# A change to a kernel

A Trainium2 kernel in Tile for eight cores. Each change is traced through the code before it is run; then its result is given, and at the end why.

## The inputs

From the reference program:

~~~python
kernel_name = 'mk_seq_postln_d1_jaxref_r4_790da4'
~~~

The reference program's inputs, by name, type and shape, before any split over the cores:

~~~text
L0_attn_x: bfloat16 [2, 2048, 256]
L0_attn_norm_w: bfloat16 [256]
L0_attn_norm_b: bfloat16 [256]
L0_attn_in_proj_w: bfloat16 [1024, 256]
L0_attn_conv_w: bfloat16 [512, 1, 4]
L0_attn_conv_b: bfloat16 [512]
L0_attn_x_proj_w: bfloat16 [33, 512]
L0_attn_dt_w: bfloat16 [512, 1]
L0_attn_dt_b: bfloat16 [512]
L0_attn_A_log: bfloat16 [512, 16]
L0_attn_D_skip: bfloat16 [512]
L0_attn_out_proj_w: bfloat16 [256, 512]
L0_ffn_router_w: bfloat16 [256, 8]
L0_ffn_router_b: bfloat16 [8]
L0_ffn_w1: bfloat16 [8, 256, 1024]
L0_ffn_b1: bfloat16 [8, 1024]
L0_ffn_w2: bfloat16 [8, 1024, 256]
L0_ffn_b2: bfloat16 [8, 256]
~~~

## The kernel

This version passes the check below.

~~~python
import numpy as np
import ml_dtypes
from concourse import mybir
import concourse.bass as bass
F = mybir.dt.float32
B = mybir.dt.bfloat16
A = mybir.ActivationFunctionType
O = mybir.AluOpType
ALL = [list(range(8))]
NP = 4
T = 128
CAP = 640
NE = 8
def input_shard_spec():
    return {}
def _consts():
    ident = np.eye(128, dtype=np.float32)
    tri = np.triu(np.ones((128, 128), np.float32))
    red = np.zeros((128, 8, 192), np.float32)
    for i in range(8):
        for dd in range(8):
            red[dd * 16:dd * 16 + 16, i, 64 + 8 * i + dd] = 1
    ind = np.zeros((128, 4, 128), np.float32)
    for q in range(4):
        ind[q, q, :] = 1
    ones = np.ones((128, 128), np.float32)
    one32 = np.zeros((128, 128), np.float32)
    one32[32] = 1
    c = np.concatenate([ident, 2 * ident, tri, ones, red.reshape(128, -1), ind.reshape(128, -1), one32], 1)
    return c.astype(ml_dtypes.bfloat16)
def _percore():
    t = np.zeros((8, 128, 160), np.float32)
    for r in range(8):
        t[r, :, 0] = 1.0 if r > 0 else 0.0
        for q in range(r):
            t[r, q, 32:160] = 1.0
    return t.astype(ml_dtypes.bfloat16)
def kernel(tc, ins, outs):
    nc = tc.nc
    v, s, g, pe = nc.vector, nc.scalar, nc.gpsimd, nc.tensor
    I = {k[3:] if k.startswith("L0_") else k: a[tuple(slice(None) for _ in a.shape)] for k, a in ins.items()}
    pid = nc.sync.partition_id()
    cdram = nc.inline_tensor(_consts(), name="ctab")
    pdram = nc.inline_tensor(_percore(), name="ptab")
    from contextlib import ExitStack
    with ExitStack() as st:
        cp = st.enter_context(tc.sbuf_pool(name="const", bufs=1))
        wk = st.enter_context(tc.sbuf_pool(name="work", bufs=2))
        sc = st.enter_context(tc.sbuf_pool(name="scan", bufs=3))
        pc3 = st.enter_context(tc.sbuf_pool(name="piece", bufs=4))
        tp = st.enter_context(tc.sbuf_pool(name="tmp", bufs=1))
        ps_gen = st.enter_context(tc.psum_pool(name="psg", bufs=6))
        ps_y = st.enter_context(tc.psum_pool(name="psy", bufs=1))
        ps_o = st.enter_context(tc.psum_pool(name="pso", bufs=1))
        with tc.manual_schedule(engines={mybir.EngineType.Activation}):
            _body(tc, nc, I, outs, pid, cdram, pdram, cp, wk, sc, pc3, tp, ps_gen, ps_y, ps_o)
def _body(tc, nc, I, outs, pid, cdram, pdram, cp, wk, sc, pc3, tp, ps_gen, ps_y, ps_o):
    v, s, g, pe = nc.vector, nc.scalar, nc.gpsimd, nc.tensor
    def setE():
        s.preload_act_table_set("natural_log_exp_and_others")
    def setG():
        s.preload_act_table_set("gelu_and_others")
    setE()
    xf = I["attn_x"].flatten_outer_dims()
    xv = xf.rearrange("(p r t) d -> p r t d", p=NP, r=8)
    ct = cp.tile([128, 4 * 128 + 1536 + 512 + 128], B, name="ct")
    ident, ident2, tri, ones = (ct[:, k * 128:(k + 1) * 128] for k in range(4))
    red = ct[:, 512:2048].rearrange("p (i c) -> p i c", i=8)
    ind = ct[:, 2048:2560].rearrange("p (q c) -> p q c", q=4)
    one32 = ct[:, 2560:2688]
    x_sb = cp.tile([128, NP, 256], B, name="x_sb")
    xh_sb = cp.tile([NP * 3, 256], B, name="xh_sb")
    vb = cp.tile([128, 16], B, name="vb")
    cw_b = cp.tile([128, 4, 4], B, name="cw_b")
    cbr = cp.tile([1, 512], B, name="cbr")
    dtr = cp.tile([1, 2, 512], B, name="dtr")
    al_b = cp.tile([128, 4, 2], B, name="al_b")
    pt = cp.tile([128, 160], B, name="pt")
    wi_n = wk.tile([128, 8, 256], B, name="wi_n", tag="oa", bufs=1)
    xw_n = wk.tile([33, 512], B, name="xw_n", tag="dl")
    wo_n = [wk.tile([128, 4, 128], B, name="wo_n", tag="hs", bufs=6) for _ in range(2)]
    wiv = I["attn_in_proj_w"].rearrange("(a p) d -> p a d", p=128)
    nc.scalar.dma_start(ct[:, :128], cdram[:, :128])
    nc.scalar.dma_start(wi_n[:, :4], wiv[:, :4])
    nc.sync.dma_start(x_sb[:, 0, :], xv[0, bass.ds(pid, 1), :, :].rearrange("o t d -> t (o d)"))
    nc.scalar.dma_start(vb[:, 0:2], I["attn_norm_w"].rearrange("(k p) -> p k", p=128))
    nc.scalar.dma_start(vb[:, 2:4], I["attn_norm_b"].rearrange("(k p) -> p k", p=128))
    nc.scalar.dma_start(cw_b[:], I["attn_conv_w"].rearrange("(a p) o k -> p a (o k)", p=128))
    prev = (pid + 7) % 8
    nc.sync.dma_start(xh_sb[0:3, :], xv[0, bass.ds(prev, 1), 125:128, :].rearrange("o t d -> (o t) d"))
    for p in range(1, NP):
        nc.sync.dma_start(xh_sb[3 * p:3 * p + 3, :], xf[bass.ds(pid * 128 + (p * 1024 - 3), 3), :])
    nc.sync.dma_start(x_sb[:, 1:, :], xv[1:, bass.ds(pid, 1), :, :].rearrange("p o t d -> t (p o) d"))
    nc.sync.dma_start(pt[:], pdram[bass.ds(pid, 1), :, :].rearrange("o p c -> p (o c)"))
    nc.scalar.dma_start(ct[:, 128:512], cdram[:, 128:512])
    nc.scalar.dma_start(wi_n[:, 4:], wiv[:, 4:])
    nc.scalar.dma_start(cbr[:], I["attn_conv_b"].rearrange("(o c) -> o c", o=1))
    nc.scalar.dma_start(xw_n[:], I["attn_x_proj_w"])
    g.dma_start(dtr[:, 0, :], I["attn_dt_w"].rearrange("c o -> o c"))
    g.dma_start(dtr[:, 1, :], I["attn_dt_b"].rearrange("(o c) -> o c", o=1))
    g.dma_start(vb[:, 4:8], I["attn_D_skip"].rearrange("(k p) -> p k", p=128))
    al = I["attn_A_log"].rearrange("(a s b d) n -> s (d n) a b", a=4, s=8, b=2)
    for b in range(2):
        nc.sync.dma_start(al_b[:, :, b], al[bass.ds(pid, 1), :, :, b].rearrange("o p a -> p (o a)"))
    nc.sync.dma_start(ct[:, 512:2048], cdram[:, 512:2048])
    g.dma_start(ct[:, 2048:], cdram[:, 2048:])
    for b in range(2):
        g.dma_start(wo_n[b][:], I["attn_out_proj_w"][b * 128:(b + 1) * 128, :].rearrange("p (a c) -> p a c", a=4))
    rw = cp.tile([128, 2, NE], B, name="rw")
    g.dma_start(rw[:], I["ffn_router_w"].rearrange("(k p) e -> p k e", p=128))
    rb = cp.tile([1, NE], B, name="rb")
    g.dma_start(rb[:], I["ffn_router_b"].rearrange("(o e) -> o e", o=1))
    bb = cp.tile([128, 2048], B, name="bb")
    g.memset(bb[:], 0.0)
    b1 = bb[:].rearrange("q (e h m) -> q e h m", e=NE, h=2)
    b2 = bb[:].rearrange("q (e d) -> q e d", e=NE)
    g.dma_start(b1[0:4], I["ffn_b1"].rearrange("e (h q m) -> q e h m", h=2, q=4))
    g.dma_start(b2[32:33], I["ffn_b2"].rearrange("(o e) d -> o e d", o=1))
    w1 = cp.tile([128, NE, 2, 1024], B, name="w1")
    w2 = cp.tile([128, NE, 8, 256], B, name="w2")
    pmask = pt[:, 0:1]
    ltsel = pt[:8, 32:160]
    def load_weights(c):
        e, w = 2 * (c % 4), c // 4
        if w == 0:
            nc.scalar.dma_start(w1[:, e:e + 2].rearrange("p e k h -> p (e k) h"),
                                I["ffn_w1"][e:e + 2].rearrange("e (k p) h -> p (e k) h", p=128))
        else:
            nc.scalar.dma_start(w2[:, e:e + 2].rearrange("p e q d -> p (e q) d"),
                                I["ffn_w2"][e:e + 2].rearrange("e (q p) d -> p (e q) d", p=128))
    eps = cp.tile([128, 1], F, name="eps")
    v.memset(eps[:], 1e-5)
    def tr_ps(shape):
        return ps_gen.tile(shape, B, name="g")
    def layer_stats(dst, src, P):
        st6 = wk.tile([P, 6], F, name="st6")
        v.bn_stats(st6[:], src)
        v.bn_aggr(dst, st6[:])
    mv = cp.tile([128, NP + 1, 2], F, name="mv")
    rs = cp.tile([128, NP + 1], F, name="rs")
    v.memset(mv[:], 1.0)
    layer_stats(mv[:, 0, :], x_sb[:, 0, :], 128)
    layer_stats(mv[:NP * 3, NP, :], xh_sb[:], NP * 3)
    s.activation(rs[:, 0:1], mv[:, 0, 1:2], A.Ln, bias=eps[:])
    s.activation(rs[:, 0:1], rs[:, 0:1], A.Exp, scale=-0.5)
    for p in range(1, NP):
        layer_stats(mv[:, p, :], x_sb[:, p, :], 128)
    s.activation(rs[:, 1:], mv[:, 1:, 1], A.Ln, bias=eps[:])
    s.activation(rs[:, 1:], rs[:, 1:], A.Exp, scale=-0.5)
    vf = cp.tile([128, 4], F, name="vf")
    v.tensor_copy(vf[:], vb[:, 0:4])
    nw, nb = vf[:, 0:2], vf[:, 2:4]
    xnh = cp.tile([NP * 3, 256], B, name="xnh")
    hT = cp.tile([128, 2, NP * 3], B, name="hT")
    def halo():
        v.tensor_scalar(xnh[:], xh_sb[:], mv[:NP * 3, NP, 0:1], rs[:NP * 3, NP:NP + 1], O.subtract, O.mult)
        ph = tr_ps([128, 2, 16])
        for k in range(2):
            pe.transpose(ph[:, k, :NP * 3], xnh[:, k * 128:(k + 1) * 128], ident[:NP * 3, :NP * 3])
        for k in range(2):
            v.tensor_scalar(hT[:, k, :], ph[:, k, :NP * 3], nw[:, k:k + 1], nb[:, k:k + 1], O.mult, O.add)
        for p in (0, 2):
            v.tensor_tensor(hT[:, :, 3 * p:3 * p + 3], hT[:, :, 3 * p:3 * p + 3], pmask[:, :, None].broadcast_to([128, 2, 3]), O.mult)
    PIECE = [dict() for _ in range(NP)]
    def preA(p):
        d = PIECE[p]
        xn = wk.tile([128, 256], B, name="xn")
        v.tensor_scalar(xn[:], x_sb[:, p, :], mv[:, p, 0:1], rs[:, p:p + 1], O.subtract, O.mult)
        pw = tr_ps([128, 2, 128])
        for k in range(2):
            pe.transpose(pw[:, k, :], xn[:, k * 128:(k + 1) * 128], ident)
        xT = wk.tile([128, 2, 131], B, name="xT")
        for k in range(2):
            s.activation(xT[:, k, 3:131], pw[:, k, :], A.Identity, bias=nb[:, k:k + 1], scale=nw[:, k:k + 1])
        yield
        v.tensor_copy(xT[:, :, 0:3], hT[:, :, 3 * p:3 * p + 3])
        xi = wk.tile([128, 4, 131], B, name="xi")
        for a2 in range(2):
            pi = ps_gen.tile([128, 2, 131], F, name="g")
            for b in range(2):
                a = 2 * a2 + b
                for k in range(2):
                    pe.matmul(pi[:, b], wiT[:, k, a * 128:(a + 1) * 128], xT[:, k], start=(b == 0 and k == 0), stop=(b == 1 and k == 1))
            s.activation(xi[:, 2 * a2:2 * a2 + 2], pi[:], A.Copy)
        yield
        pcv = ps_gen.tile([128, 4, 128], F, name="g")
        for a in range(4):
            pe.matmul(pcv[:, a], cbr[:, a * 128:(a + 1) * 128], ones[0:1, :], start=a == 0, stop=False)
            for k in range(4):
                pe.matmul(pcv[:, a], diag[:, 4 * a + k, :], xi[:, a, k:k + 128], start=False, stop=(a == 3 and k == 3))
        th = wk.tile([128, 4, 128], B, name="th")
        s.activation(th[:], pcv[:], A.Tanh)
        xc = wk.tile([128, 4, 128], B, name="xc")
        v.scalar_tensor_tensor(xc[:], th[:], 1.0, pcv[:], O.add, O.mult)
        yield
        pz = ps_gen.tile([128, 4, 128], F, name="g")
        for a in range(4):
            for k in range(2):
                pe.matmul(pz[:, a], wiT[:, k, 512 + a * 128:512 + (a + 1) * 128], xT[:, k, 3:131], start=(a == 0 and k == 0), stop=(a == 3 and k == 1))
        thz = wk.tile([128, 4, 128], B, name="thz", tag="th")
        s.activation(thz[:], pz[:], A.Tanh)
        sz = pc3.tile([128, 4, 128], B, name="sz")
        v.scalar_tensor_tensor(sz[:], thz[:], 1.0, pz[:], O.add, O.mult)
        yield
        px0 = ps_gen.tile([1, 128], F, name="g")
        for a in range(4):
            pe.matmul(px0[:], xwT[:, a, 0:1], xc[:, a], start=a == 0, stop=a == 3)
        xr = wk.tile([1, 128], B, name="xr")
        v.tensor_copy(xr[:], px0[:])
        bc = wk.tile([128, 2, 128], B, name="bc")
        pb = ps_gen.tile([128, 2, 128], F, name="g")
        for w in range(2):
            for a in range(4):
                pe.matmul(pb[:, w], wx[:, a, w, :], xc[:, a], start=(w == 0 and a == 0), stop=(w == 1 and a == 3))
        v.tensor_copy(bc[:], pb[:])
        d.update(xc=xc, xr=xr, bc=bc, sz=sz)
    early = [preA(0), preA(1)]
    setG()
    next(early[0])
    halo()
    next(early[1])
    wiT = cp.tile([128, 2, 1024], B, name="wiT")
    for hh in range(2):
        for k in range(2):
            pw = tr_ps([128, 4, 128])
            for a in range(4):
                pe.transpose(pw[:, a, :], wi_n[:, hh * 4 + a, k * 128:(k + 1) * 128], ident)
            v.tensor_scalar(wiT[:, k, hh * 512:(hh + 1) * 512], pw[:].rearrange("p a c -> p (a c)"), 1.0 if hh == 0 else 0.5, None, O.mult)
    v.tensor_scalar(cw_b[:], cw_b[:], 0.5, None, O.mult)
    diag = cp.tile([128, 16, 128], B, name="diag")
    v.tensor_tensor(diag[:], ident[:, None, :].broadcast_to([128, 16, 128]),
                    cw_b[:].rearrange("p a k -> p (a k)")[:, :, None].broadcast_to([128, 16, 128]), O.mult)
    v.tensor_scalar(cbr[:], cbr[:], 0.5, None, O.mult)
    xwT = cp.tile([128, 4, 33], B, name="xwT")
    px = tr_ps([128, 4, 64])
    for a in range(4):
        pe.transpose(px[:, a, :33], xw_n[:, a * 128:(a + 1) * 128], ident[:33, :33])
    v.tensor_copy(xwT[:], px[:, :, :33])
    wx = cp.tile([128, 4, 2, 128], B, name="wx")
    for q in range(2):
        for a in range(4):
            g.tensor_copy(wx[:, a, q, :].rearrange("p (d n) -> p d n", d=8),
                          xwT[:, a, None, 1 + 16 * q:17 + 16 * q].broadcast_to([128, 8, 16]))
    An = cp.tile([128, 8], F, name="An")
    woT = cp.tile([128, 4, 256], B, name="woT")
    def late_prep():
        s.activation(An[:], al_b[:].rearrange("p a b -> p (a b)"), A.Exp)
        v.tensor_scalar(An[:], An[:], -1.0, None, O.mult)
        for b in range(2):
            pw = tr_ps([128, 4, 128])
            for a in range(4):
                pe.transpose(pw[:, a, :], wo_n[b][:, a, :], ident)
            v.tensor_copy(woT[:, :, b * 128:(b + 1) * 128], pw[:])
    def preB(p):
        d = PIECE[p]
        xc, xr, bc = d["xc"], d["xr"], d["bc"]
        pv = ps_gen.tile([128, 4, 128], F, name="g")
        for a in range(4):
            pe.matmul(pv[:, a], dtr[:, 0, a * 128:(a + 1) * 128], xr[:], start=a == 0, stop=False)
            pe.matmul(pv[:, a], dtr[:, 1, a * 128:(a + 1) * 128], ones[0:1, :], start=False, stop=a == 3)
        ex = wk.tile([128, 4, 128], F, name="ex", bufs=1)
        s.activation(ex[:], pv[:], A.Abs)
        s.activation(ex[:], ex[:], A.Exp, scale=-1.0)
        s.activation(ex[:], ex[:], A.Ln, bias=1.0)
        dl = wk.tile([128, 4, 128], B, name="dl")
        v.scalar_tensor_tensor(dl[:], pv[:], 0.0, ex[:], O.max, O.add)
        dxs = wk.tile([128, 4, 128], B, name="dxs")
        v.tensor_tensor(dxs[:], dl[:], xc[:], O.mult)
        bca = pc3.tile([128, 8, 2, 128], B, name="bca", bufs=3)
        dla = pc3.tile([64, 8, 128], B, name="dla", bufs=2)
        dxa = pc3.tile([64, 8, 128], B, name="dxa", bufs=2)
        with tc.collective(replica_groups=ALL, shared_outs=[bca[:], dla[:], dxa[:]], sems=3) as cc:
            i0 = cc.remote_dma_broadcast_einops(bca[:].rearrange("p r q t -> p r (q t)"), bc[:].rearrange("p q t -> p (q t)"),
                                                remote_sem=cc.sems[0], repeat="R p f -> S p R f")
            pat = dict(rearrange="R (S j) a f -> S (a j) R f", sizes={"S": 8, "j": 16})
            i1 = cc.remote_dma_broadcast_einops(dla[:], dl[:], remote_sem=cc.sems[1], **pat)
            i2 = cc.remote_dma_broadcast_einops(dxa[:], dxs[:], remote_sem=cc.sems[2], **pat)
            cc.wait_inc(cc.sems[0], i0, acquire=[bca[:]])
            cc.wait_inc(cc.sems[1], i1, acquire=[dla[:]])
            cc.wait_inc(cc.sems[2], i2, acquire=[dxa[:]])
        xcD = pc3.tile([128, 4, 128], B, name="xcD")
        g.tensor_tensor(xcD[:], xc[:], vb[:, 4:8, None].broadcast_to([128, 4, 128]), O.mult)
        d.update(bca=bca, dla=dla, dxa=dxa, xcD=xcD)
    def scanE(p):
        d = PIECE[p]
        d["da"], d["b"] = [], []
        for i in range(8):
            dx = sc.tile([128, 8, 128], B, name="dx")
            nc.sync.dma_start(dx[:].rearrange("p r t -> p (r t)"),
                              d["dxa"][8 * i:8 * i + 8].rearrange("p r t -> p (r t)")[:, None].broadcast_to([8, 16, 1024]))
            da = sc.tile([128, 1024], B, name="da", bufs=8)
            nc.sync.dma_start(da[:], d["dla"][8 * i:8 * i + 8].rearrange("p r t -> p (r t)")[:, None].broadcast_to([8, 16, 1024]))
            s.activation(da[:], da[:], A.Exp, scale=An[:, i:i + 1])
            if p < 2 and i % 2 == 0:
                load_weights(4 * p + i // 2)
            b = sc.tile([128, 1024], B, name="b")
            eng = g if i % 8 != 7 else v
            eng.tensor_tensor(b[:].rearrange("p (r t) -> p r t", r=8), dx[:], d["bca"][:, :, 0, :], O.mult)
            d["da"].append(da)
            d["b"].append(b)
    hlast = [None] * 8
    def scanD(p):
        d = PIECE[p]
        py = ps_y.tile([128, 8, 64], F, name="py")
        for i in range(8):
            h_ = sc.tile([128, 1024], B, name="h", bufs=2)
            v.tensor_tensor_scan(h_[:], d["da"][i][:], d["b"][i][:], 0.0 if p % 2 == 0 else hlast[i], O.mult, O.add)
            if p % 2 == 0:
                hlast[i] = cp.tile([128, 1], F, name=f"hl{p}_{i}")[:]
                g.tensor_copy(hlast[i], h_[:, 1023:1024])
            hc = sc.tile([128, 8, 128], B, name="hc", bufs=2)
            v.tensor_tensor(hc[:], h_[:].rearrange("p (r t) -> p r t", r=8), d["bca"][:, :, 1, :], O.mult)
            for h in range(2):
                pe.matmul(py[:], red[:, i, 64 - 64 * h:192 - 64 * h], hc[:, :, 64 * h:64 * h + 64], start=(i == 0 and h == 0), stop=(i == 7 and h == 1))
        d["py"] = py
    cnts = []
    def post1(p):
        d = PIECE[p]
        ysb = wk.tile([128, 8, 64], B, name="ysb", bufs=1)
        s.activation(ysb[:], d["py"][:], A.Copy)
        ya = wk.tile([128, 8, 64], B, name="ya", bufs=1)
        with tc.collective(replica_groups=ALL, shared_outs=[ya[:]], sems=1) as cc:
            (r0,) = cc.sems
            inc = cc.remote_dma_broadcast_einops(
                ya[:], ysb[:], remote_sem=r0, rearrange="R (c j) S t -> S (R j) c t", sizes={"j": 16})
            cc.wait_inc(r0, inc, acquire=[ya[:]])
        gt = wk.tile([128, 4, 128], B, name="gt")
        for h in range(2):
            v.tensor_tensor(gt[:, :, 64 * h:64 * h + 64], ya[:, 4 * h:4 * h + 4, :], d["xcD"][:, :, 64 * h:64 * h + 64], O.add)
        v.tensor_tensor(gt[:], gt[:], d["sz"][:], O.mult)
        pa = ps_gen.tile([128, 256], F, name="g")
        pe.matmul(pa[:], ident2, x_sb[:, p, :], start=True, stop=False)
        for a in range(4):
            pe.matmul(pa[:], gt[:, a, :], woT[:, a, :], start=False, stop=a == 3)
        mvp = wk.tile([128, 2], F, name="mvp")
        layer_stats(mvp[:], pa[:], 128)
        r1 = wk.tile([128, 1], F, name="r1")
        s.activation(r1[:], mvp[:, 1:2], A.Ln, bias=eps[:])
        s.activation(r1[:], r1[:], A.Exp, scale=-0.5)
        x1 = wk.tile([128, 256], B, name="x1")
        v.tensor_scalar(x1[:], pa[:], mvp[:, 0:1], r1[:], O.subtract, O.mult)
        pw = tr_ps([128, 2, 128])
        for k in range(2):
            pe.transpose(pw[:, k, :], x1[:, k * 128:(k + 1) * 128], ident)
        x1T = wk.tile([128, 2, 128], B, name="x1T")
        v.tensor_copy(x1T[:], pw[:])
        pl_ = ps_gen.tile([128, NE], F, name="g")
        pe.matmul(pl_[:], ones[0:1, :], rb[:], start=True, stop=False)
        for k in range(2):
            pe.matmul(pl_[:], x1T[:, k, :], rw[:, k, :], start=False, stop=k == 1)
        lg = wk.tile([128, NE], F, name="lg")
        v.tensor_copy(lg[:], pl_[:])
        m8 = wk.tile([128, 8], F, name="m8")
        v.max(m8[:], lg[:])
        mk = wk.tile([128, NE], B, name="mk")
        v.tensor_scalar(mk[:], lg[:], m8[:, 1:2], None, O.is_ge)
        pcn = ps_gen.tile([1, NE], F, name="g")
        pe.matmul(pcn[:], ones[:, 0:1], mk[:], start=True, stop=True)
        cn = wk.tile([1, NE], B, name="cn")
        v.tensor_copy(cn[:], pcn[:])
        ca = cp.tile([8, NE], B, name=f"ca{p}")
        with tc.collective(replica_groups=ALL, shared_outs=[ca[:]], sems=1) as cc:
            (r0,) = cc.sems
            inc = cc.remote_dma_broadcast_einops(ca[:], cn[:], remote_sem=r0, repeat="R o e -> S (R o) e")
            cc.wait_inc(r0, inc, acquire=[ca[:]])
        cnts.append(ca)
        nm = wk.tile([128, 1], F, name="nm")
        v.tensor_scalar(nm[:], m8[:, 0:1], -1.0, None, O.mult)
        sm = wk.tile([128, 1], F, name="sm")
        ge = wk.tile([128, NE], F, name="ge")
        s.activation(ge[:], lg[:], A.Exp, bias=nm[:], accum_out=sm[:])
        rc = wk.tile([128, 1], F, name="rc")
        v.reciprocal(rc[:], sm[:])
        gm = wk.tile([128, NE], F, name="gm")
        v.scalar_tensor_tensor(gm[:], ge[:], rc[:], mk[:], O.mult, O.mult)
        pp = ps_gen.tile([128, NE], F, name="g")
        pe.matmul(pp[:], tri, mk[:], start=True, stop=False)
        for q in range(p):
            pe.matmul(pp[:], ones[:8, :], cnts[q][:], start=False, stop=False)
        pe.matmul(pp[:], ltsel, ca[:], start=False, stop=True)
        w = wk.tile([128, NE], F, name="w")
        v.scalar_tensor_tensor(w[:], pp[:], CAP + 0.5, gm[:], O.is_lt, O.mult)
        d.update(x1=x1, x1T=x1T, w=w)
    def moeG(p):
        d = PIECE[p]
        d["hs"] = []
        for e in range(NE):
            for h in range(2):
                phh = ps_gen.tile([128, 4, 128], F, name="g")
                pe.matmul(phh[:], b1[:, e, h, :], ind, start=True, stop=False)
                for q in range(4):
                    for k in range(2):
                        c = (h * 4 + q) * 128
                        pe.matmul(phh[:, q, :], w1[:, e, k, c:c + 128], d["x1T"][:, k, :], start=False, stop=(q == 3 and k == 1))
                hs = wk.tile([128, 4, 128], B, name="hs", bufs=6)
                s.activation(hs[:], phh[:], A.Gelu)
                d["hs"].append(hs)
    def moeE(p):
        d = PIECE[p]
        acc = wk.tile([128, 256], F, name="acc")
        for e in range(NE):
            po = ps_o.tile([128, 256], F, name="po")
            pe.matmul(po[:], one32, b2[:, e, :], start=True, stop=False)
            for h in range(2):
                for q in range(4):
                    pe.matmul(po[:], d["hs"][2 * e + h][:, q, :], w2[:, e, h * 4 + q, :], start=False, stop=(h == 1 and q == 3))
            v.scalar_tensor_tensor(acc[:], po[:], d["w"][:, e:e + 1], d["x1"][:] if e == 0 else acc[:], O.mult, O.add)
        mv2 = wk.tile([128, 2], F, name="mv2")
        layer_stats(mv2[:], acc[:], 128)
        r2 = wk.tile([128, 1], F, name="r2")
        s.activation(r2[:], mv2[:, 1:2], A.Ln, bias=eps[:])
        s.activation(r2[:], r2[:], A.Exp, scale=-0.5)
        ot = wk.tile([128, 256], B, name="ot")
        v.tensor_scalar(ot[:], acc[:], mv2[:, 0:1], r2[:], O.subtract, O.mult)
        oa = wk.tile([128, 8, 256], B, name="oa", bufs=1)
        with tc.collective(replica_groups=ALL, shared_outs=[oa[:]], sems=1) as cc:
            (r0,) = cc.sems
            inc = cc.remote_dma_broadcast_einops(oa[:], ot[:], remote_sem=r0, repeat="R p f -> S p R f")
            cc.wait_inc(r0, inc, acquire=[oa[:]])
        of = outs[0][:, :, :].flatten_outer_dims().rearrange("(p r t) d -> p t r d", p=NP, r=8)
        nc.sync.dma_start(of[p], oa[:])
    def lock(*gens):
        gens = list(gens)
        while gens:
            gens = [q for q in gens if next(q, 0) is None]
    lock(*early)
    setE()
    preB(0)
    preB(1)
    late_prep()
    scanE(0)
    setG()
    lock(preA(2), preA(3))
    setE()
    preB(2)
    preB(3)
    scanD(0)
    scanE(1)
    scanD(1)
    post1(0)
    setG()
    moeG(0)
    setE()
    scanE(2)
    moeE(0)
    scanD(2)
    post1(1)
    setG()
    moeG(1)
    setE()
    scanE(3)
    moeE(1)
    scanD(3)
    post1(2)
    setG()
    moeG(2)
    setE()
    moeE(2)
    post1(3)
    setG()
    moeG(3)
    setE()
    moeE(3)
~~~

## The check

Each version is built for the chip and then run in the instruction-level simulator with its race detector on. The run must end, and the outputs must be finite and agree with the reference within bounds. A version can fail by a data race, a semaphore race, a deadlock, NaN or inf, wrong values, a read of memory that it has not written, or a refusal by the build. The simulator fills memory that was never written with NaN and refuses most reads of bytes that still belong to an earlier tile. Tile gives a tile its slot at its first write; tiles of one tag take their slots in the order in which the code first writes them, while other ready work may be reordered; a deadlock over slots is found when the kernel is built. The race detector takes semaphore waits and drains, with what follows from them, as order. Queue order serves between TensorE's matmuls and transposes, except in the row-tile case below; on another engine it does not order a compute instruction's write after an earlier compute instruction's read, whatever the distance. It also counts as data races, when nothing orders them, two engines on one PSUM bank and 32-partition quadrant, reads included; two matmuls from different row tiles of one tiling mode into one bank and quadrant; and two Pool instructions in which different Q7 cores both read or both write the same 16 partitions, the cores being counted from each operand's start partition. A wait on an engine's compute instruction covers its earlier compute instructions. Most reads of SBUF or PSUM bytes last written under another tensor's name are refused, padding included.

## Change 1, to the kernel above

~~~diff
--- before.py
+++ after.py
@@ -128,6 +128,8 @@
         else:
             nc.scalar.dma_start(w2[:, e:e + 2].rearrange("p e q d -> p (e q) d"),
                                 I["ffn_w2"][e:e + 2].rearrange("e (q p) d -> p (e q) d", p=128))
+    for c in range(3):
+        load_weights(c)
     eps = cp.tile([128, 1], F, name="eps")
     v.memset(eps[:], 1e-5)
     def tr_ps(shape):
@@ -291,8 +293,8 @@
             da = sc.tile([128, 1024], B, name="da", bufs=8)
             nc.sync.dma_start(da[:], d["dla"][8 * i:8 * i + 8].rearrange("p r t -> p (r t)")[:, None].broadcast_to([8, 16, 1024]))
             s.activation(da[:], da[:], A.Exp, scale=An[:, i:i + 1])
-            if p < 2 and i % 2 == 0:
-                load_weights(4 * p + i // 2)
+            if (p == 0 and i == 0) or (p == 1 and i % 2 == 0):
+                load_weights(3 + i // 2 + p)
             b = sc.tile([128, 1024], B, name="b")
             eng = g if i % 8 != 7 else v
             eng.tensor_tensor(b[:].rearrange("p (r t) -> p r t", r=8), dx[:], d["bca"][:, :, 0, :], O.mult)
@@ -317,7 +319,7 @@
     def post1(p):
         d = PIECE[p]
         ysb = wk.tile([128, 8, 64], B, name="ysb", bufs=1)
-        s.activation(ysb[:], d["py"][:], A.Copy)
+        v.tensor_copy(ysb[:], d["py"][:])
         ya = wk.tile([128, 8, 64], B, name="ya", bufs=1)
         with tc.collective(replica_groups=ALL, shared_outs=[ya[:]], sems=1) as cc:
             (r0,) = cc.sems
@@ -364,6 +366,10 @@
             inc = cc.remote_dma_broadcast_einops(ca[:], cn[:], remote_sem=r0, repeat="R o e -> S (R o) e")
             cc.wait_inc(r0, inc, acquire=[ca[:]])
         cnts.append(ca)
+        d.update(x1=x1, x1T=x1T, m8=m8, lg=lg, mk=mk, ca=ca)
+    def post2(p):
+        d = PIECE[p]
+        m8, lg, mk, ca = d["m8"], d["lg"], d["mk"], d["ca"]
         nm = wk.tile([128, 1], F, name="nm")
         v.tensor_scalar(nm[:], m8[:, 0:1], -1.0, None, O.mult)
         sm = wk.tile([128, 1], F, name="sm")
@@ -380,7 +386,7 @@
         pe.matmul(pp[:], ltsel, ca[:], start=False, stop=True)
         w = wk.tile([128, NE], F, name="w")
         v.scalar_tensor_tensor(w[:], pp[:], CAP + 0.5, gm[:], O.is_lt, O.mult)
-        d.update(x1=x1, x1T=x1T, w=w)
+        d.update(w=w)
     def moeG(p):
         d = PIECE[p]
         d["hs"] = []
@@ -429,35 +435,21 @@
     preB(1)
     late_prep()
     scanE(0)
+    scanD(0)
     setG()
     lock(preA(2), preA(3))
     setE()
     preB(2)
     preB(3)
-    scanD(0)
     scanE(1)
-    scanD(1)
-    post1(0)
-    setG()
-    moeG(0)
-    setE()
-    scanE(2)
-    moeE(0)
-    scanD(2)
-    post1(1)
-    setG()
-    moeG(1)
-    setE()
-    scanE(3)
-    moeE(1)
-    scanD(3)
-    post1(2)
-    setG()
-    moeG(2)
-    setE()
-    moeE(2)
-    post1(3)
-    setG()
-    moeG(3)
-    setE()
-    moeE(3)
+    for p in range(NP):
+        post1(p)
+        post2(p)
+        if p + 1 < NP:
+            scanD(p + 1)
+        setG()
+        moeG(p)
+        setE()
+        if p + 2 < NP:
+            scanE(p + 2)
+        moeE(p)
~~~

### Trace

1. Hunks in order.
 - Hunk 1 adds `for c in range(3): load_weights(c)` right after the definition. It touches `w1` and the Activation queue.
 - Hunk 2 replaces the condition and index of `load_weights` in `scanE`. It touches `w1` and `w2`.
 - Hunk 3 moves the `ysb` copy from ScalarE to `v.tensor_copy(ysb[:], d["py"][:])`. It touches the one `psy` buffer and `ysb` (bufs=1).
 - Hunks 4 and 5 split `post1` into `post1` and `post2`, passing `m8`, `lg`, `mk`, `ca` through `d`.
 - Hunk 6 reorders the driver: `scanD(0)` before `preA(2)`/`preA(3)`; then per piece `post1`, `post2`, `scanD(p+1)`, `moeG(p)`, `scanE(p+2)`, `moeE(p)`.

2. Is every weight slice loaded exactly once, before its first read? `e, w = 2 * (c % 4), c // 4`. The early loop gives c=0,1,2, so `w1` e=0..5. In `scanE(0)`, i=0 gives 3+0+0=3, so `w1` e=6,7. In `scanE(1)`, i=0,2,4,6 gives 4,5,6,7, so `w2` e=0..7. Pieces 2 and 3 load nothing. `moeG(0)` and `moeE(0)` come after `scanE(1)` in the code, so all eight loads precede the readers and Tile records the dependence. The coverage is complete.

3. Are the early DMAs legal where they stand? `w1` and `w2` are tiles of `cp` made above the function, and `I["ffn_w1"]` is only read. No earlier tile held the bytes of `w1`. The destination has 128 partitions and a contiguous last dimension of 1024 bf16, so each partition has four runs; descriptor counts stay far below 65,535 per engine. They sit on the Activation queue ahead of `s.activation(rs...)` and wait on no data. That costs time only.

4. Is the new copy legal? The source is [128, 8, 64] fp32, 2 KiB per partition, one PSUM bank. The destination is bf16 in SBUF, the same shape. The Trainium skill's PSUM page lets VectorE read PSUM in any dtype; the 4-byte rule concerns writes to PSUM. There is one PSUM input. The operand is legal.

5. Can the DVE read meet a PE write in that bank? `py` has bufs=1. `scanD(p+1)` writes a new `py` only once the slot of `py(p)` is released, and the release depends on the `ysb` copy. The copy depends on the last matmul of `scanD(p)` (i=7, h=1). Bank sharing is closed by `ps_y` being its own pool with one tile. For `ysb` itself, the second write waits on the broadcast that read the first, which Tile tracks through the collective.

6. Does `post1(p)` always find `py`? `scanD(0)` runs before the loop, `scanD(1)` in trip 0, `scanD(2)` in trip 1, `scanD(3)` in trip 2; trip 3 runs none. Each `scanD(p+1)` needs `d["da"]`, `d["b"]`: `scanE(0)` and `scanE(1)` run before the loop, `scanE(2)` in trip 0 after `scanD(1)`, `scanE(3)` in trip 1 after `scanD(2)`. All keys exist. `hlast` is set by pieces 0 and 2 and used by 1 and 3, in the order 0,1,2,3.

7. Slots of the scan tiles. `da` has 8: `scanE(1)` fills slots released by `scanD(0)`, which now stands earlier in the code; `scanE(2)` follows `scanD(1)`. `b` has 3: in `scanE(1)`, `b[3]` waits for the scan of `b[0]` in `scanD(1)`, which stands after `post1(0)` and `post2(0)`. Does that scan wait on them? It needs `da`, `b`, `hlast[0]` and an `h` slot. For that scan the `h` slot (bufs=2) is released by `scanD(0)`; for later scans of `scanD(1)`, `h` is released by the `hc` product, and `hc` by the matmul into `py(1)`, which needs the `ysb` copy of `post1(0)`. That copy needs only `scanD(0)`. No cycle follows.

8. The narrow place is `preB(3)`. `dla` and `dxa` have bufs=2, so `dxa(3)` waits for the eight `dx` reads of `scanE(1)`. `dx[7]` needs `dx[4]` consumed by `b[4]`, which needs the scan of `b[1]` in `scanD(1)`, which per step 7 needs at most the `ysb` copy. Suppose collectives go out in code order: the `ya` broadcast of `post1(0)` sits behind `preB(3)`. Nothing in `scanD(1)` reads `ya`, so the chain ends. With the copy on DVE it no longer stands behind ACT's fixed order. DVE is not manually scheduled, so ready scans may go ahead of `gt`. `bca` has 3: `bca(3)` waits for `scanD(0)`, which now precedes it.

9. ACT's fixed order, the only one written by hand: exps of `scanE(0)`, `preA(2)`/`preA(3)`, `preB(2)`/`preB(3)`, exps of `scanE(1)`, `post1(0)` Ln/Exp, `post2(0)` Exp, 16 Gelus, exps of `scanE(2)`, `moeE(0)` Ln/Exp. Can a Gelu wait on a later ACT instruction? `hs` has 6, so the seventh Gelu waits for `moeE(0)`'s matmuls of e=0. Those need `po`, `w2` and earlier `hs`; `po` is released by the DVE accumulate, which needs `w` from `post2(0)` and `x1`. None uses a later ACT instruction. Exps of `scanE(2)` need `da` slots from `scanD(1)`, whose inputs come from earlier ACT work. The last trip has no `scanE` and no `scanD`, so it is simpler.

10. PSUM tag `g`, six slots. `post1(0)` uses `pa, pw, pl_, pcn`, then `post2(0)` `pp`, then 16 `phh`, then `post1(1)`. `pp` holds a slot until `ca` arrives, and that broadcast needs nothing from `moeG`. `scanD` and `moeE` take no `g` slot. This closes.

11. Names of the split. `post2` reads `m8`, `lg`, `mk`, `ca`, all put in `d` by `post1`; `x1`, `x1T` go there too, and `w` is added for `moeE`. `post2(p)` runs straight after `post1(p)`, so bufs=2 tiles are not overtaken. `cnts[q]` for q<p were appended earlier.

12. Activation tables. `post1` and `post2` use Ln and Exp under `setE()`, the Gelus follow `setG()`, and `scanE`/`moeE` follow `setE()`. The removed ACT copy leaves no function outside its set.

13. Collective order across cores: `preB` 0 to 3, then `ya`, `ca`, `oa` per piece, the same on every core. Tile allocations do not change, so the space sum stands.

14. Weighing: no fault was found. The riskiest new access is the DVE read of `py` with one buffer, ahead of `scanD(p+1)`; it is closed by `py = ps_y.tile(...)` waiting for the release that this copy gives. Remaining doubt lies in the scheduling of `preB(3)`'s collective. The forecast is that the version passes.

Verdict before the run: it passes the check (chance of passing: 88 in 100).

### Result

The version passed the check.

## Why change 1 passed

A near version deadlocked:

~~~text
concourse.bass_interp.DeadlockException: Deadlock detected!
Tile po_1265 (needed by I-1266, InstMatmult from kernel.py::409) is waiting for a slot of tag 'po' (without tag= or offset=, a tile's tag is its name) of pool 'pso' (bufs=1); all of that tag's slots are held by po_1254.
Tile b_1209 (needed by I-1210, InstTensorTensor from kernel.py::300) is waiting for a slot of tag 'b' (without tag= or offset=, a tile's tag is its name) of pool 'scan' (bufs=3); all of that tag's slots are held by b_1188, b_1195, b_1202.
[cut]
~~~

From that version to this one:

~~~diff
--- before.py
+++ after.py
@@ -445,4 +445,5 @@
     for p in range(NP):
         post1(p)
+        post2(p)
         if p + 1 < NP:
             scanD(p + 1)
@@ -452,4 +453,3 @@
         if p + 2 < NP:
             scanE(p + 2)
-        post2(p)
         moeE(p)
~~~

The risky spot is the loop between the six `hs` slots, the single `po` slot and the hand-ordered Activation queue (code: `tc.manual_schedule(engines={mybir.EngineType.Activation})`). `moeG` needs 16 `hs` tiles. The ninth Gelu reuses the slot of `hs[2]`, which the e=1 matmuls of `moeE(p)` read. Those need `po` again, released only by the accumulate that reads `d["w"][:, e:e + 1]`. `w` comes from `post2(p)`, whose `s.activation(ge[:], lg[:], A.Exp, ...)` runs on Activation.

Here `post2(p)` directly follows `post1(p)`, so that Exp is ahead of all 16 Gelus of `moeG(p)`. The accumulate can run, `po` turns over and `hs` slots come free.

The near version puts `post2(p)` after `moeG(p)` and `scanE(p + 2)`. The Exp then waits behind the ninth Gelu, which waits for `po`, which waits for the Exp. The message shows the `po` link of this: `po_1265` waits while `po_1254` holds the slot. The full `b` tag is likely a consequence: the `da` Exps of `scanE(p + 2)` are also behind the blocked Gelus, so no scan frees a `b`. The message does not name the Gelu or Exp; the code gives them. The rule is the code's fixed Activation order with its `bufs` counts.

On a chip. No chip run of this version is shown, and a pass in the simulator leaves that open.

The trace in hindsight. The forecast was right. Step 9 decided it: it followed the Gelu's `hs` slot through `po` and `w` to `post2(0)` and found no later Activation instruction. It stopped at the seventh Gelu, which needs only e=0; the ninth is the first to need a second `po`, and the same chain covers it.

Step 8 is false in "needs at most the `ysb` copy": the scan of `b[1]` also needs the Exp on its `da`, on Activation after the `preB(3)` activations, and it does not need that copy, since its `h` slot (bufs=2) is released by `scanD(0)`. No cycle results. Step 8 also supposes collectives go out in code order, a guess. The pass settles its doubt over `preB(3)` for the simulator. Step 14 ranked `py` above the Exp order.

To carry over. When code is moved around on a hand-ordered engine, follow each slot wait past the first full turn of the tag (here the ninth Gelu), and check that every instruction of that engine on which the slot's release depends is issued earlier there.
